# A change to a kernel

A Trainium2 kernel in raw Bass. Each change is traced through the code before it is run; then its result is given, and at the end why.

## The inputs

From the reference program:

~~~python
kernel_name = 'mk_gnn_preln_d4_gnn_r16_358d30'
~~~

The reference program's inputs, by name, type and shape:

~~~text
x: float32 [3125, 64]
src: int32 [100000]
dst: int32 [100000]
edge_attr_64: float32 [100000, 64]
L0_gnn_Ws: float32 [4, 64, 256]
L0_gnn_attn_l: float32 [4, 4, 64]
L0_gnn_attn_r: float32 [4, 4, 64]
L0_gnn_gat_bias: float32 [4, 256]
L0_gnn_h_bias: float32 [64]
L1_gnn_msg_W1: float32 [192, 128]
L1_gnn_msg_b1: float32 [128]
L1_gnn_msg_W2: float32 [128, 64]
L1_gnn_msg_b2: float32 [64]
L1_gnn_node_W1: float32 [128, 128]
L1_gnn_node_b1: float32 [128]
L1_gnn_node_W2: float32 [128, 64]
L1_gnn_node_b2: float32 [64]
L1_gnn_ln_scale: float32 [64]
L1_gnn_ln_offset: float32 [64]
L2_gnn_Wl: float32 [3, 64, 64]
L2_gnn_Wr: float32 [3, 64, 64]
L2_gnn_b: float32 [3, 64]
L2_gnn_gamma: float32 [3, 64]
L2_gnn_beta: float32 [3, 64]
L2_gnn_Wp: float32 [64, 192]
L2_gnn_bp: float32 [64]
L3_gnn_W: float32 [64, 64]
L3_gnn_b: float32 [64]
~~~

## The kernel

This version passes the check below. Parts that the changes do not touch are left out, as marked.

~~~python
from contextlib import ExitStack
import numpy as np
import concourse.bass as bass
from concourse import mybir
from concourse.alu_op_type import AluOpType as ALU
f32 = mybir.dt.float32
bf16 = mybir.dt.bfloat16
f16 = mybir.dt.float16
i32 = mybir.dt.int32
ACT = mybir.ActivationFunctionType
AX = mybir.AxisListType
N, E, D = 3125, 100000, 64
P = 125
T = N // P
GT = 5
NG = T // GT
ROWLEN = P
NROW = E // ROWLEN
HALF = NROW // 2
BLK = 4
NBLK = E // BLK
CH = 8
BPC = CH // BLK
HEADS = 4
L0, L2 = 4, 3
HID = 128
KEYCAP = 4095
KEYMUL = 4096
FAR = -1.0e30
MAXG = E // CH + (E // P) // CH + 3 * T + 2
AW = HEADS * (D + 1)
ROW0 = D + 1 + HEADS + 1
WIN = 784
WT, WP = 7, 112
BANK = 512
EXACT = 2048
RING = 5
PASSES = L2 + 1
def build(nc, x_in, src_in, dst_in, attr_in, W0, al0, ar0, gb0, hb0, mW1, mb1, mW2, mb2, nW1, nb1,
          nW2, nb2, lnS, lnO, Wl2, Wr2, b2_, gam2, bet2, Wp2, bp2, W3, b3, out):
    ctx = ExitStack()
    with ctx:
        def sb(name, shape, dt=f32):
            return ctx.enter_context(nc.sbuf_tensor(name, shape, dt))
        def pb(name, shape):
            return ctx.enter_context(nc.psum_tensor(name, shape, f32))
        def sem(name):
            return ctx.enter_context(nc.semaphore(name))
        def dram(name, shape, dt=f32):
            return nc.dram_tensor(name, shape, dt, kind="Internal").ap()
        starts_d = dram("starts_d", [N + 1], i32)
        keys_d = dram("keys_d", [N])
        meta_d = dram("meta_d", [N, 4], i32)
        rec_d = dram("rec_d", [MAXG, P, CH + BPC], i32)
        tab0_d = dram("tab0_d", [N + 1, ROW0])
        tab1_d = dram("tab1_d", [N + 1, HID + 1])
        tab2_d = dram("tab2_d", [N + 1, D])
        hist_d = dram("hist_d", [64 * 64, 1])
        cnt_d = dram("cnt_d", [L0 * WIN, N], f16)
        invd_d = dram("invd_d", [N])
        ident = sb("ident", [128, 128])
        ones = sb("ones", [1, 128])
        tail_end = sb("tail_end", [1, 1], i32)
        nodeid = sb("nodeid", [P, T])
        nodeid_i = sb("nodeid_i", [P, T], i32)
# ... lines 66 to 76 left out
        def share(part, parts, shape, dt=f32):
            words = int(np.prod(shape)) if dt in (f32, i32) else (int(np.prod(shape)) + 1) // 2
            lo = at[part]
            at[part] = lo + words
            assert at[part] <= 23620, (part, at[part])
            v = arena[0:parts, lo:lo + words]
            v = v if dt == f32 else v.bitcast(dt)[:, 0:int(np.prod(shape))]
            names = ["a", "b", "c"][:len(shape)]
            if len(shape) > 1:
                v = v.rearrange(f"p ({' '.join(names)}) -> p {' '.join(names)}", **dict(zip(names, shape)))
            return v
# ... lines 88 to 127 left out
        idx = sb("idx", [P, 2, CH + BPC], i32)
        rows = sb("rows", [P, 2, CH, HID + 1])
        zz = sb("zz", [P, CH + 1, HEADS])
        pz = sb("pz", [P, CH + 1, HEADS])
        pe = sb("pe", [P, CH + 1, HEADS])
        mnew = sb("mnew", [P, HEADS])
        acc = sb("acc", [P, HEADS, D + 1])
        prod = share("first", P, [CH, HEADS, D + 1])
        rsave = sb("rsave", [P, HEADS])
        ids8 = sb("ids8", [P, CH])
        wofs = sb("wofs", [P, 1])
        iota_w_i = share("first", P, [WIN], i32)
        iota_w = share("first", P, [WIN], f16)
# ... lines 141 to 164 left out
        OHC = NROW // T
# ... lines 166 to 202 left out
        WL = sb("WL", [D, L0 + 1, 2 * HEADS])
# ... lines 204 to 208 left out
        def bank(b, parts=128, n=1):
            return ps[0:parts, b * BANK:(b + n) * BANK]
        firsts_ps = bank(0, P, 2).rearrange("p (b c) -> p b c", b=2)[:, :, 0:HALF]
        acc_ps = bank(0, P)[:, 0:AW].rearrange("p (h d) -> p h d", h=HEADS)
        ctT_ps = bank(1, WP).bitcast(f16)[:, 0:WT * 128].rearrange("p (k c) -> p k c", k=WT)
        cnt_ps = bank(2, P, 2).rearrange("p (b c) -> p b c", b=2)[:, :, 0:WIN // 2]
# ... lines 215 to 269 left out
        s_rows = sem("rows_ready")
        s_free = sem("rows_free")
        s_z = sem("scores_ready")
        s_p = sem("probs_ready")
        s_u = sem("tile_sums_ready")
        s_uTp = sem("sums_transposed")
# ... lines 276 to 289 left out
        s_mm = sem("group_product_made")
        s_mms = sem("group_product_copied")
        s_mm2 = sem("group_second_product_made")
        s_mm2s = sem("group_second_product_used")
        s_bn = sem("features_centered")
        s_bns = sem("feature_deviation_made")
        s_scale = sem("feature_scale_made")
        s_hTall = sem("features_normed")
        s_stage = sem("layer_weights_staged")
        s_tab1 = sem("message_table_made")
        s_tab2 = sem("sum_tables_made")
        s_land1 = [sem(f"message_rows_landed{i}") for i in range(2)]
        s_at = sem("edge_features_staged")
        s_atTp = sem("edge_features_transposed")
        s_atT = sem("edge_transpose_copied")
        s_pre = sem("node_parts_staged")
        s_hidp = sem("hidden_made")
        s_hid = sem("hidden_rectified")
        s_msg = sem("messages_made")
        s_msgu = sem("messages_used")
        s_oh = sem("one_hots_made")
        s_hist = sem("counts_made")
        s_histo = sem("counts_summed")
        s_histst = sem("counts_stored")
        s_deg = sem("counts_gathered")
        s_srcc = sem("senders_loaded")
        s_out = sem("output_ready")
        s_own = sem("tile_begun")
        s_ones = sem("one_hots_of_chunk_made")
        s_prod = sem("weighted_rows_made")
        s_accp = sem("weighted_rows_summed")
        s_cnt = sem("window_counted")
        s_cntu = sem("one_hots_used")
        s_cb = sem("counts_copied")
        s_ctTp = sem("window_counts_transposed")
        s_ctT = sem("window_transpose_copied")
        s_cntst = sem("window_counts_stored")
        s_dense = sem("count_bound_made")
        s_invd = sem("inverse_degrees_made")
        s_invst = sem("inverse_degrees_stored")
        s_invb = sem("inverse_degrees_spread")
        s_parts = sem("feature_parts_made")
        s_ring = [sem(f"counts_landed{i}") for i in range(RING)]
        s_ringf = sem("counts_tile_used")
        s_aggp = sem("sums_in_psum")
        s_aggT = sem("sums_copied")
        s_fstart = sem("features_ready_to_transpose")
        s_trall = sem("features_transposed_all")
        s_hTc = sem("features_transpose_kept")
        s_y = sem("layer_product_made")
        s_yc = sem("layer_product_kept")
        s_back = sem("features_back_by_node")
        s_backc = sem("new_table_rows_copied")
        s_xd = sem("layer_added_to_x")
        s_aggtr = sem("gathered_sums_transposed")
        s_outst = sem("output_stored")
        MAXC = MAXG - 1
        def wait_reg(eng, sem_, value):
            eng.wait_ge(sem_, value).then_inc(s_gate, 1)
        def is_dense(eng):
            return eng.value_load(dense_i[0:1, 0:1], min_val=0, max_val=1)
        def chunk_range(eng, t):
            lo = eng.value_load(cs_i[0:1, bass.ds(t, 1)], min_val=0, max_val=MAXC)
            hi = eng.value_load(cs_i[0:1, bass.ds(t + 1, 1)], min_val=1, max_val=MAXC)
            return lo, hi
        def chunk_count(eng):
            return eng.value_load(cs_i[0:1, T:T + 1], min_val=2, max_val=MAXC)
        block = ctx.enter_context(nc.Block())
        @block.sync
        def _(eng):
            with nc.allow_non_contiguous_dma("the receivers of every 125th edge, and node records"):
                eng.dma_start(firsts_i[:, :], dst_in.rearrange("(k m) -> m k", m=ROWLEN)[0:1, :])\
                   .then_inc(s_first, 16)
                for l in range(L0):
                    eng.dma_start(W0k[:, l, :, :], W0[l].rearrange("k (h d) -> k h d", h=HEADS)).then_inc(s_w0, 16)
                    for hh in range(2):
                        eng.dma_start(W0s[hh * D:(hh + 1) * D, l, :, :],
                                      W0[l].rearrange("k (a b d) -> k b a d", a=2, b=2)[:, hh]).then_inc(s_w0, 16)
                eng.dma_start(alr[:, 0, :, :, :], al0.unsqueeze(0).to_broadcast([D, L0, HEADS, D])).then_inc(s_w0, 16)
                eng.dma_start(alr[:, 1, :, :, :], ar0.unsqueeze(0).to_broadcast([D, L0, HEADS, D])).then_inc(s_w0, 16)
# ... lines 370 to 406 left out
                eng.dma_start(tab0_d[N:N + 1, 0:D + 1], padrow[:, 0:D + 1]).then_inc(s_pad, 16)
                eng.dma_start(tab0_d[N:N + 1, D + 1:ROW0],
                              padrow[:, HID + 1:HID + 2 + HEADS]).then_inc(s_pad, 16)
                eng.dma_start(tab1_d[N:N + 1, :], padrow[:, 0:HID + 1]).then_inc(s_pad, 16)
# ... lines 411 to 420 left out
                def load_index(c, b):
                    eng.dma_start(idx[:, b, :], rec_d[bass.ds(c, 1)].rearrange("o p c -> (o p) c"))\
                       .then_inc(s_idx[b], 16)
                def relay_pass(k, landed, per_chunk):
                    with eng.Fori(0, pairs) as n:
                        following = eng.snap((n + 1) % pairs)
                        for b in range(2):
                            eng.wait_ge(landed[b], (k * pairs + n + 1) * 16 * per_chunk).then_inc(s_rows, 1)
                            load_index(following * 2 + b, b)
# ... lines 430 to 450 left out
        def _(eng):
# ... lines 452 to 500 left out
            def scatter_table(table, width, k):
                for t in range(T):
                    eng.indirect_dma_start(out=table, out_offset=bass.IndirectOffsetOnAxis(ap=perm[:, t:t + 1], axis=0),
                                           in_=tab[:, t, 0:width], in_offset=None).then_inc(s_tabst, 16)
                wait_reg(eng, s_tabst, (k + 1) * 16 * T)
            attr_blocks = attr_in.rearrange("(k m) d -> k (m d)", m=BLK)
            def gather_pass(k, table, width, landed, edges=False):
                with eng.Fori(0, pairs) as n:
                    for b in range(2):
                        eng.wait_ge(s_idx[b], (k * pairs + n + 1) * 16)
                        wait_reg(eng, s_free, (k * pairs + n) * 2 + b + 1)
                        for s in range(CH):
                            eng.indirect_dma_start(out=rows[:, b, s, 0:width], out_offset=None, in_=table,
                                                   in_offset=bass.IndirectOffsetOnAxis(ap=idx[:, b, s:s + 1], axis=0))\
                               .then_inc(landed[b], 16)
# ... lines 516 to 521 left out
            with eng.Fori(0, L0) as layer:
                wait_reg(eng, s_tabr, (layer + 1) * T)
                scatter_table(tab0_d, ROW0, layer)
                gather_pass(layer, tab0_d, ROW0, s_land)
            eng.wait_ge(s_tab1, 2)
            scatter_table(tab1_d, HID + 1, L0)
# ... lines 528 to 537 left out
                    for t in range(T):
                        b = t % RING
                        wait_reg(eng, s_ringf, layer * T + (t + 1))
                        eng.indirect_dma_start(out=cring[:, b, :], out_offset=None, in_=cnt_d,
                                               in_offset=bass.IndirectOffsetOnAxis(ap=perm[:, t:t + 1], axis=0))\
                           .then_inc(s_ring[b], 16)
            with eng.If(dense == 0):
                with eng.Fori(0, PASSES) as layer:
                    wait_reg(eng, s_tab2, layer + 1)
                    scatter_table(tab2_d, D, layer + (L0 + 1))
                    gather_pass(layer + (L0 + 1), tab2_d, D, s_land)
            eng.wait_ge(s_out, 1)
            for t in range(T):
                eng.indirect_dma_start(out=out, out_offset=bass.IndirectOffsetOnAxis(ap=perm[:, t:t + 1], axis=0),
                                       in_=x[:, t, :], in_offset=None).then_inc(s_outst, 16)
            eng.wait_ge(s_outst, 16 * T)
        @block.scalar
        def _(eng):
            def deviations(k):
                eng.wait_ge(s_var, k)
                eng.activation(std[:, :], stat[:, :], ACT.Sqrt).then_inc(s_std, 1)
            deviations(1)
            for g in range(NG):
                j = slice(g * GT, (g + 1) * GT)
                eng.wait_ge(s_itr, g + 1)
                eng.activation(tr5[0:D, :, :], tr_ps[0:D, :, 0:P], ACT.Copy).then_inc(s_itrs, 1)
                eng.wait_ge(s_imm, g + 1)
                eng.activation(tab[:, j, D + 1:D + 1 + HEADS], mm_ps[:, :, 0:HEADS], ACT.Copy)
                eng.activation(er[:, j, :], mm_ps[:, :, HEADS:2 * HEADS], ACT.Copy)
                eng.drain().then_inc(s_tabr, GT)
            def tile_rest(layer, t):
                done = layer * T + t + 1
                eng.wait_ge(s_hn, done)
                eng.activation(hs[:, :], hn_ps, ACT.Copy).then_inc(s_hs, 1)
                eng.activation(tab[:, bass.ds(t, 1), 0:D].rearrange("p o d -> p (o d)"), hn_ps, ACT.Copy)
                eng.wait_ge(s_hTp, done)
                eng.activation(hT[:, :], hT_ps, ACT.Copy).then_inc(s_hT, 1)
                eng.wait_ge(s_elr, done)
                eng.activation(tab[:, bass.ds(t, 1), D + 1:D + 1 + HEADS].rearrange("p o d -> p (o d)"),
                               elr_ps[:, 0:HEADS], ACT.Copy)
                eng.activation(er[:, bass.ds(t, 1), :].rearrange("p o d -> p (o d)"),
                               elr_ps[:, HEADS:2 * HEADS], ACT.Copy)
                eng.drain().then_inc(s_tabr, 1)
                eng.wait_ge(s_cntst, done * 16)
                eng.wait_ge(s_ctTp, done)
                eng.activation(ctT, ctT_ps[:, :, 0:P], ACT.Copy).then_inc(s_ctT, 1)
                eng.wait_ge(s_ctT, done)
                eng.dma_start(cnt_d[bass.ds(layer * WIN, WIN), bass.ds(t * P, P)].rearrange("(k p) i -> p k i", p=WP),
                              ctT).then_inc(s_cntst, 16)
            eng.wait_ge(s_cs, 1)
            chunks = chunk_count(eng)
            with eng.Fori(0, L0) as layer:
                with eng.Fori(0, T) as t:
                    lo, hi = chunk_range(eng, t)
                    done = layer * T + t + 1
                    eng.wait_ge(s_z, layer * chunks + lo + 1)
                    eng.activation(pe[:, :, :], pz[:, :, :], ACT.Exp).then_inc(s_p, 1)
                    with eng.If(t > 0):
                        tile_rest(layer, eng.snap((t + (T - 1)) % T))
                    with eng.Fori(lo + 1, hi) as c:
                        eng.wait_ge(s_z, layer * chunks + c + 1)
                        eng.activation(pe[:, :, :], pz[:, :, :], ACT.Exp).then_inc(s_p, 1)
                    eng.wait_ge(s_cnt, done)
                    eng.activation(cb.rearrange("p (b c) -> p b c", b=2), cnt_ps, ACT.Copy).then_inc(s_cb, 1)
                    eng.wait_ge(s_uTp, done)
                    eng.activation(uT[:, :, :], uT_ps, ACT.Copy).then_inc(s_uT, 1)
                tile_rest(layer, T - 1)
            eng.wait_ge(s_wTp, 1)
            eng.activation(wT[:, :, :], wT_ps, ACT.Copy).then_inc(s_wT, 1)
            deviations(2)
            for g in range(NG):
                j = slice(g * GT, (g + 1) * GT)
                eng.wait_ge(s_tr, g + 1)
                eng.activation(tr5[0:D, :, :], tr_ps[0:D, :, 0:P], ACT.Copy).then_inc(s_trs, 1)
                eng.wait_ge(s_mm, g + 1)
                eng.activation(tab[:, j, 0:HID], mm_ps, ACT.Copy).then_inc(s_mms, 1)
            eng.drain().then_inc(s_tab1, 1)
            with eng.Fori(0, T) as t:
                lo, hi = chunk_range(eng, t)
                with eng.Fori(lo, hi) as c:
                    eng.wait_ge(s_rows, chunks * L0 + c + 1)
                    eng.activation(at_s[:, :, :], attr[:, bass.ds(c % 2, 1), :, :].rearrange("p o s d -> p (o s) d"),
                                   ACT.Copy).then_inc(s_at, 1)
                    eng.wait_ge(s_atTp, c + 1)
                    eng.activation(atT[:, :, :], atT_ps, ACT.Copy).then_inc(s_atT, 1)
                    for q in range(2):
                        eng.wait_ge(s_hidp, c * 2 + q + 1)
                        eng.activation(hidT[:, q, :, :], hid_ps[q], ACT.Relu).then_inc(s_hid, 1)
            eng.wait_ge(s_w1, 16 * 13)
            for g in range(NG):
                eng.wait_ge(s_tr, NG + g + 1)
                eng.activation(tr5[:, :, :], tr_ps[:, :, 0:P], ACT.Copy).then_inc(s_trs, 1)
                eng.wait_ge(s_mm, NG + g + 1)
                eng.activation(zT5[:, :, :], mmT_ps[:, :, 0:P], ACT.Relu, bias=nb1c[:, 0:1]).then_inc(s_mms, 1)
            deviations(3)
            deviations(4)
            eng.wait_ge(s_trall, 1)
            eng.activation(hTall, tiles_ps[0:D, :, 0:P], ACT.Copy).then_inc(s_hTc, 1)
            dense = is_dense(eng)
            def gathered_sums(k):
                with eng.If(dense == 0):
                    eng.wait_ge(s_aggtr, k)
                    eng.activation(aggT[0:D, :].rearrange("p (t n) -> p t n", n=P), tiles_ps[0:D, :, 0:P], ACT.Copy)\
                       .then_inc(s_aggT, 1)
            with eng.Fori(0, L2) as layer:
# ... lines 643 to 648 left out
                eng.wait_ge(s_scale, layer + 1)
                eng.activation(hTall, yT, ACT.Relu, bias=bnst[:, 6:7], scale=bnst[:, 5:6]).then_inc(s_hTall, 1)
                eng.wait_ge(s_back, layer + 1)
                eng.activation(tab[:, :, 0:D], tiles_ps[0:P, :, 0:D], ACT.Copy).then_inc(s_backc, 1)
            deviations(5)
            eng.wait_ge(s_trall, 2)
            eng.activation(hTall, tiles_ps[0:D, :, 0:P], ACT.Copy).then_inc(s_hTc, 1)
            deviations(6)
            gathered_sums(PASSES)
        @block.tensor
        def _(eng):
            eng.wait_ge(s_firstf, 1)
            eng.wait_ge(s_const, 1)
            for b in range(2):
                last = eng.matmul(firsts_ps[:, b, :], ones[0:1, 0:P], firsts[0:1, b * HALF:(b + 1) * HALF],
                                  start=True, stop=True)
            last.then_inc(s_firstp, 1)
            eng.wait_ge(s_WL, 1)
            eng.wait_ge(s_h, 1)
            for g in range(NG):
                if g:
                    eng.wait_ge(s_tabr, g * GT)
                for j in range(GT):
                    last = eng.transpose(tr_ps[0:D, j, 0:P], h[:, g * GT + j, :], ident[0:P, 0:P])
                last.then_inc(s_itr, 1)
                eng.wait_ge(s_itrs, g + 1)
                for j in range(GT):
                    last = eng.matmul(mm_ps[:, j, 0:2 * HEADS], tr5[0:D, j, :], WL[:, 0, :], start=True, stop=True)
                last.then_inc(s_imm, 1)
            eng.wait_ge(s_cs, 1)
            chunks = chunk_count(eng)
            eng.wait_ge(s_tabr, T)
            def sum_chunk(c):
                wait_reg(eng, s_prod, c + 1)
                for k in range(CH):
                    last = eng.matmul(acc_ps, ident[0:P, 0:P], prod[:, k, :, :], start=(k == 0), stop=(k == CH - 1))
                last.then_inc(s_accp, 1)
                wait_reg(eng, s_ones, c + 1)
                for k in range(CH):
                    for b in range(2):
                        last = eng.matmul(cnt_ps[:, b, :], ident16[0:P, 0:P],
                                          onehot[:, k, b * (WIN // 2):(b + 1) * (WIN // 2)],
                                          start=False, stop=False, skip_group_check=True)
                last.then_inc(s_cntu, 1)
            def tile_rest(layer, t):
                done = layer * T + t + 1
                wait_reg(eng, s_uT, done)
                wl = W0s[:, bass.ds(layer, 1), :, :].rearrange("p o k d -> p (o k) d")
                eng.matmul(hn_ps, uT[:, 0, :], wl[:, 0, :], start=True, stop=False)
                eng.matmul(hn_ps, uT[:, 1, :], wl[:, 1, :], start=False, stop=False)
                eng.matmul(hn_ps, ident[0:P, 0:P], gbs[:, bass.ds(layer, 1), :].rearrange("p o d -> p (o d)"),
                           start=False, stop=True).then_inc(s_hn, 1)
                wait_reg(eng, s_hs, done)
                eng.transpose(hT_ps, hs[:, :], ident[0:P, 0:P]).then_inc(s_hTp, 1)
                wait_reg(eng, s_hT, done)
                eng.matmul(elr_ps, hT[:, :], WL[:, bass.ds(layer + 1, 1), :].rearrange("p o d -> p (o d)"),
                           start=True, stop=True).then_inc(s_elr, 1)
                wait_reg(eng, s_cb, done + 1)
                for k in range(WT):
                    last = eng.transpose(ctT_ps[:, k, 0:P], cb[:, k * WP:(k + 1) * WP], ident16[0:P, 0:P])
                last.then_inc(s_ctTp, 1)
            with eng.Fori(0, L0) as layer:
                with eng.Fori(0, T) as t:
                    done = layer * T + t + 1
                    lo, hi = chunk_range(eng, t)
                    wait_reg(eng, s_own, done)
                    own = tab[:, bass.ds(t, 1), 0:D + 1].to_broadcast([P, HEADS, D + 1])
                    eng.matmul(acc_ps, ident[0:P, 0:P], own, start=True, stop=True).then_inc(s_accp, 1)
                    wait_reg(eng, s_cb, done)
                    for b in range(2):
                        eng.matmul(cnt_ps[:, b, :], ident16[0:P, 0:P], zeros16[:, 0:WIN // 2], start=True, stop=False,
                                   skip_group_check=True)
                    with eng.If(t > 0):
                        tile_rest(layer, eng.snap((t + (T - 1)) % T))
                    with eng.Fori(lo, hi) as c:
                        sum_chunk(layer * chunks + c)
                    for b in range(2):
                        last = eng.matmul(cnt_ps[:, b, :], ident16[0:P, 0:P], zeros16[:, 0:WIN // 2], start=False, stop=True,
# ... lines 727 to 759 left out
            with eng.Fori(0, T) as t:
                lo, hi = chunk_range(eng, t)
                wait_reg(eng, s_oh, t + 1)
                for k in range(OHC):
                    last = eng.matmul(hist_ps, oh[:, 0, k, :], oh[:, 1, k, :], start=(k == 0), stop=(k == OHC - 1))
                last.then_inc(s_hist, 1)
                with eng.Fori(lo, hi) as c:
                    wait_reg(eng, s_at, c + 1)
                    for k in range(CH // 2):
# ... lines 769 to 801 left out
            def transpose_features(k):
                eng.wait_ge(s_h, 2 + k)
                for t in range(T):
                    last = eng.transpose(tiles_ps[0:D, t, 0:P], h[:, t, :], ident[0:P, 0:P])
                last.then_inc(s_trall, 1)
                eng.wait_ge(s_hTc, k)
# ... lines 808 to 859 left out
        def _(eng):
            V = nc.vector
# ... lines 862 to 878 left out
            for t in range(T):
                V.tensor_scalar(wide[:, 0:ROWLEN], drows[:, t, :], nodeid[:, t:t + 1], 0.0, ALU.is_lt, ALU.add,
                                accum_out=pf[0][:, t:t + 1])
                V.drain()
            V.scalar_tensor_tensor(pf[1][:, :], krow[:, :], float(ROWLEN), pf[0][:, :], ALU.mult, ALU.add)
            V.drain()
            V.tensor_copy(start_i[:, :], pf[1][:, :]).then_inc(s_start, 2)
# ... lines 886 to 891 left out
            V.drain()
            V.scalar_tensor_tensor(pf[4][:, :], pf[2][:, :], float(-BLK), pf[3][:, :], ALU.mult, ALU.add)
            V.drain()
            V.tensor_scalar(pi[1][:, :], pf[4][:, :], float(BLK - 1), None, ALU.add)
            V.drain()
            V.tensor_scalar(pi[2][:, :], pi[1][:, :], 2, None, ALU.logical_shift_right)
            V.drain()
            V.tensor_scalar(pf[0][:, :], pi[2][:, :], float(KEYCAP), float(KEYMUL), ALU.min, ALU.mult)
            V.tensor_scalar(pi[1][:, :], pi[2][:, :], 1.0, None, ALU.add)
            V.drain()
# ... lines 902 to 916 left out
            V.tensor_copy(perm[:, :], meta[:, :, 0]).then_inc(s_perm, 1)
            V.tensor_copy(tab[:, :, ROW0 - 1], meta[:, :, 0])
            V.tensor_scalar(pi[0][:, :], meta[:, :, 1], 2, None, ALU.logical_shift_right)
            V.tensor_copy(pf[1][:, :], meta[:, :, 1])
# ... lines 921 to 927 left out
            V.drain().then_inc(s_nch, 1)
            V.scalar_tensor_tensor(edge_cur[:, :, 1], edge_cur[:, :, 0], float(-BLK), pf[1][:, :], ALU.mult, ALU.add)
            V.scalar_tensor_tensor(edge_cur[:, :, 2], edge_cur[:, :, 0], float(-BLK), pf[2][:, :], ALU.mult, ALU.add)
            V.memset(cs_a[:, 0:1], 0.0)
            V.memset(cs_b[:, 0:1], 0.0)
# ... lines 933 to 951 left out
            V.drain().then_inc(s_cs, 1)
            chunks = chunk_count(eng)
            V.sem_inc(s_recfree, 2)
            with eng.Fori(0, T) as t:
                lo, hi = chunk_range(eng, t)
                V.tensor_copy(cur[:, :], edge_cur[:, bass.ds(t, 1), :].rearrange("p o c -> p (o c)"))
                with eng.Fori(lo, hi) as c:
                    bix = blk_ix[:, bass.ds(c % 2, 1), :].rearrange("p o c -> p (o c)")
                    raw = raw_src[:, bass.ds(c % 2, 1), :].rearrange("p o c -> p (o c)")
# ... lines 961 to 965 left out
                    V.drain()
                    V.scalar_tensor_tensor(vmask[:, 1, :], iota8[:, :], cur[:, 2:3], vmask[:, 0, :], ALU.is_lt, ALU.mult)
                    eng.wait_ge(s_recfree, c + 1)
                    wait_reg(eng, s_rawrdy, c + 1)
                    V.drain()
                    V.scalar_tensor_tensor(prod[:, 0, 0, 0:CH], raw, float(-N), vmask[:, 1, :], ALU.add, ALU.mult)
                    V.tensor_tensor(cur[:, :], cur[:, :], step3[:, :], ALU.add)
                    V.tensor_copy(rec[:, CH:CH + BPC], bix)
                    V.drain()
                    V.tensor_scalar(rec[:, 0:CH], prod[:, 0, 0, 0:CH], float(N), None, ALU.add)
                    V.drain().then_inc(s_recm, 1)
            eng.wait_ge(s_w0, 16 * (3 * L0 + 4))
            V.memset(WL[:, :, :], 0.0)
            V.drain()
            for k in range(2):
                for l in range(L0):
                    V.tensor_tensor(sq[0:D, 0:HEADS, :], W0k[:, l, :, :], alr[:, k, l, :, :], ALU.mult)
                    V.drain()
                    V.tensor_reduce(WL[:, l, k * HEADS:(k + 1) * HEADS], sq[0:D, 0:HEADS, :], AX.X, ALU.add)
# ... lines 985 to 987 left out
            def normed(k, inp, outp, relu):
                V.tensor_reduce(stat[:, :], inp[:, :, :], AX.X, ALU.add)
                V.drain()
                V.tensor_scalar(stat[:, :], stat[:, :], 1.0 / D, None, ALU.mult)
                V.drain()
                V.tensor_tensor(xc[:, :, :], inp[:, :, :], stat[:, :].unsqueeze(2).to_broadcast([P, T, D]), ALU.subtract)
                V.drain()
                V.tensor_tensor(sq[:, :, :], xc[:, :, :], xc[:, :, :], ALU.mult)
                V.drain()
                V.tensor_reduce(stat[:, :], sq[:, :, :], AX.X, ALU.add)
                V.drain()
                V.tensor_scalar(stat[:, :], stat[:, :], 1.0 / D, 1e-5, ALU.mult, ALU.add).then_inc(s_var, 1)
                eng.wait_ge(s_std, k)
                V.reciprocal(rstd[:, :], std[:, :])
                V.drain()
                V.tensor_tensor(sq[:, :, :], xc[:, :, :], rstd[:, :].unsqueeze(2).to_broadcast([P, T, D]), ALU.mult)
                V.drain()
                if relu:
                    V.tensor_scalar(outp[:, :, :], sq[:, :, :], 0.0, None, ALU.max)
                else:
                    V.tensor_copy(outp[:, :, :], sq[:, :, :])
                V.drain()
            eng.wait_ge(s_x, 16 * T)
            normed(1, x, h, True)
            V.tensor_copy(tab[:, :, 0:D], h[:, :, :])
            V.memset(tab[:, :, D:D + 1], 1.0)
            V.memset(wofs[:, :], 0.0)
            V.drain().then_inc(s_h, 1)
            V.sem_inc(s_free, 2)
            V.sem_inc(s_cntu, 1)
            V.sem_inc(s_cb, 1)
            V.sem_inc(s_cntst, 16)
            with eng.Fori(0, L0) as layer:
                wait_reg(eng, s_tabr, (layer + 1) * T)
                with eng.Fori(0, T) as t:
                    lo, hi = chunk_range(eng, t)
                    own = tab[:, bass.ds(t, 1), :].rearrange("p o c -> p (o c)")
                    er_t = er[:, bass.ds(t, 1), :].rearrange("p o c -> p (o c)")
                    V.drain()
                    V.tensor_tensor(mnew[:, :], own[:, D + 1:D + 1 + HEADS], er_t, ALU.add)
                    V.memset(acc[:, :, :], 0.0)
                    V.memset(rsave[:, :], 0.0)
                    V.drain().then_inc(s_own, 1)
                    V.scalar_tensor_tensor(zz[:, CH, :], mnew[:, :], 0.2, mnew[:, :], ALU.mult, ALU.max)
                    V.drain()
                    with eng.Fori(lo, hi) as c:
                        eng.wait_ge(s_rows, layer * chunks + c + 1)
                        R = rows[:, bass.ds(c % 2, 1), :, :].rearrange("p o s c -> p (o s) c")
                        V.tensor_tensor(zz[:, 0:CH, :], R[:, :, D + 1:D + 1 + HEADS],
                                        er_t.unsqueeze(1).to_broadcast([P, CH, HEADS]), ALU.add)
                        V.drain()
                        V.scalar_tensor_tensor(zz[:, 0:CH, :], zz[:, 0:CH, :], 0.2, zz[:, 0:CH, :], ALU.mult, ALU.max)
                        V.drain()
                        V.tensor_reduce(mnew[:, :], zz[:, :, :].rearrange("p s h -> p h s"), AX.X, ALU.max)
                        V.drain()
                        V.tensor_tensor(pz[:, :, :], zz[:, :, :], mnew[:, :].unsqueeze(1).to_broadcast([P, CH + 1, HEADS]),
                                        ALU.subtract).then_inc(s_z, 1)
                        V.drain()
                        V.tensor_copy(zz[:, CH, :], mnew[:, :])
                        eng.wait_ge(s_p, layer * chunks + c + 1)
                        V.tensor_tensor(acc[:, :, :], acc[:, :, :],
                                        rsave[:, :].unsqueeze(2).to_broadcast([P, HEADS, D + 1]), ALU.mult)
                        V.drain()
                        eng.wait_ge(s_accp, c + (layer * chunks + layer * T + t + 1))
                        V.tensor_tensor(acc[:, :, :], acc[:, :, :], acc_ps, ALU.add)
                        V.tensor_copy(rsave[:, :], pe[:, CH, :])
                        V.tensor_tensor(prod, R[:, :, 0:D + 1].unsqueeze(2).to_broadcast([P, CH, HEADS, D + 1]),
                                        pe[:, 0:CH, :].unsqueeze(3).to_broadcast([P, CH, HEADS, D + 1]), ALU.mult)
                        V.tensor_scalar(ids8[:, :], R[:, :, ROW0 - 1], wofs[:, 0:1], None, ALU.add).then_inc(s_free, 1)
                        V.drain().then_inc(s_prod, 1)
                        eng.wait_ge(s_cntu, c + (layer * chunks + 1))
                        for k in range(CH):
                            last = V.tensor_scalar(onehot[:, k, :], iota_w, ids8[:, k:k + 1], None, ALU.is_equal)
                        last.then_inc(s_ones, 1)
                    V.drain()
                    V.tensor_tensor(acc[:, :, :], acc[:, :, :],
                                    rsave[:, :].unsqueeze(2).to_broadcast([P, HEADS, D + 1]), ALU.mult)
                    V.drain()
                    eng.wait_ge(s_accp, hi + (layer * chunks + layer * T + t + 1))
                    V.tensor_tensor(acc[:, :, :], acc[:, :, :], acc_ps, ALU.add)
                    V.drain()
                    V.reciprocal(rden[:, :], acc[:, :, D])
                    V.drain()
                    V.tensor_tensor(u[:, :, :], acc[:, :, 0:D], rden[:, :].unsqueeze(2).to_broadcast([P, HEADS, D]),
                                    ALU.mult).then_inc(s_u, 1)
                V.tensor_scalar(wofs[:, :], wofs[:, :], float(-WIN), None, ALU.add)
                V.drain()
            eng.wait_ge(s_tabr, (L0 + 1) * T)
            V.tensor_tensor(x[:, :, :], x[:, :, :], tab[:, :, 0:D], ALU.add)
            V.drain()
            V.tensor_tensor(x[:, :, :], x[:, :, :], hbb[:, :].unsqueeze(1).to_broadcast([P, T, D]), ALU.add)
            V.drain()
            normed(2, x, h, True)
            V.tensor_copy(cat[:, :, 0:D], h[:, :, :])
            V.memset(tab[:, :, HID:HID + 1], 1.0)
            V.drain().then_inc(s_h, 1)
            eng.wait_ge(s_w1, 16 * 13)
            for g in range(NG):
                j = slice(g * GT, (g + 1) * GT)
                eng.wait_ge(s_mm2, g + 1)
                V.tensor_tensor(Bn[:, j, :], mm2_ps, b1b[:, :].unsqueeze(1).to_broadcast([P, GT, HID]), ALU.add)\
                 .then_inc(s_mm2s, 1)
            eng.wait_ge(s_srcc, 16)
            V.tensor_scalar(hilo_i[:, 0, :], srcs_i[:, :], 6, None, ALU.logical_shift_right)
# ... lines 1092 to 1096 left out
            with eng.Fori(0, T) as t:
                lo, hi = chunk_range(eng, t)
                hl = hilo[:, :, bass.ds(t * OHC, OHC)]
                for k in range(2):
# ... lines 1101 to 1105 left out
                with eng.Fori(lo, hi) as c:
                    wait_reg(eng, s_rows, chunks * L0 + c + 1)
                    R = rows[:, bass.ds(c % 2, 1), :, :].rearrange("p o s c -> p (o s) c")
                    for q in range(2):
# ... lines 1110 to 1112 left out
                    V.drain()
                    eng.wait_ge(s_at, c + 1).then_inc(s_free, 1)
                    for q in range(2):
                        eng.wait_ge(s_msg, c * 2 + q + 1)
# ... lines 1117 to 1119 left out
                        V.scalar_tensor_tensor(msgs[:, q, :, :], msgs[:, q, :, :], 0.0,
                                               real[:, q::2].unsqueeze(2).to_broadcast([P, CH // 2, D]), ALU.max, ALU.mult)
                    V.drain()
                    V.tensor_reduce(msum[:, :], msgs[:, :, :, :].rearrange("p q k d -> p d (q k)"), AX.X, ALU.add)
# ... lines 1124 to 1138 left out
            normed(3, y, y, False)
            V.tensor_tensor(y[:, :, :], y[:, :, :], lnSb[:, :].unsqueeze(1).to_broadcast([P, T, D]), ALU.mult)
            V.tensor_tensor(x[:, :, :], x[:, :, :], h[:, :, :], ALU.add)
            V.drain()
# ... lines 1143 to 1157 left out
            def sum_pass(k):
                with eng.Fori(0, T) as t:
                    lo, hi = chunk_range(eng, t)
                    V.memset(macc[:, :], 0.0)
                    with eng.Fori(lo, hi) as c:
                        eng.wait_ge(s_rows, chunks * k + c + 1)
                        R = rows[:, bass.ds(c % 2, 1), :, :].rearrange("p o s c -> p (o s) c")
                        V.tensor_reduce(msum[:, :], R[:, :, 0:D].rearrange("p s d -> p d s"), AX.X, ALU.add)\
                         .then_inc(s_free, 1)
                        V.drain()
                        V.tensor_tensor(macc[:, :], macc[:, :], msum[:, :], ALU.add)
# ... lines 1169 to 1173 left out
            def sums(k, scaled):
                with eng.If(dense == 1):
# ... lines 1176 to 1184 left out
                    if scaled:
                        V.tensor_tensor(aggT, allT_ps, invd_b, ALU.mult).then_inc(s_aggT, 1)
                    else:
                        V.tensor_copy(aggT, allT_ps).then_inc(s_aggT, 1)
                with eng.If(dense == 0):
                    V.memset(aggT[D:2 * D, :], 0.0)
                    sum_pass(k + (L0 + 1))
                    if scaled:
                        V.tensor_tensor(agg[:, :, :], agg[:, :, :], invd[:, :].unsqueeze(2).to_broadcast([P, T, D]),
                                        ALU.mult)
                    V.drain().then_inc(s_parts, 1)
            eng.wait_ge(s_invb, 16)
            with eng.Fori(0, L2) as layer:
# ... lines 1198 to 1206 left out
                V.drain()
                V.tensor_scalar(bnst[:, 0:1], bnst[:, 0:1], 1.0 / N, None, ALU.mult)
                V.drain()
                V.tensor_scalar(yT[:, :, :], yT[:, :, :], bnst[:, 0:1], None, ALU.subtract)
                V.drain()
                V.tensor_tensor_reduce(out=aggT[0:D, :], in0=yT[:, :, :].rearrange("p t n -> p (t n)"),
                                       in1=yT[:, :, :].rearrange("p t n -> p (t n)"), scale=1.0, scalar=0.0,
                                       op0=ALU.mult, op1=ALU.add, accum_out=bnst[:, 3:4])
                V.drain()
                V.tensor_scalar(bnst[:, 1:2], bnst[:, 3:4], 1.0 / N, 1e-5, ALU.mult, ALU.add).then_inc(s_bn, 1)
                eng.wait_ge(s_bns, layer + 1)
                V.reciprocal(bnst[:, 7:8], bnst[:, 2:3])
                V.drain()
                V.tensor_tensor(bnst[:, 5:6], bnst[:, 7:8], bnc[:, 1, bass.ds(layer, 1)], ALU.mult)
                V.tensor_copy(bnst[:, 6:7], bnc[:, 2, bass.ds(layer, 1)])
                V.drain().then_inc(s_scale, 1)
# ... lines 1223 to 1238 left out
            V.drain()
            V.tensor_tensor(tab[:, :, 0:D], y[:, :, :], dinv[:, :].unsqueeze(2).to_broadcast([P, T, D]), ALU.mult)
            V.tensor_scalar(stat[:, :], deg[:, :], 1.0, None, ALU.add)
            V.drain().then_inc(s_tab2, 1)
            V.reciprocal(rstd[:, :], stat[:, :])
            V.drain()
            V.tensor_tensor(rstd[:, :], rstd[:, :], dinv[:, :], ALU.mult)
            V.drain()
            sums(L2, False)
            eng.wait_ge(s_y, L2 + 2)
            V.tensor_tensor(y[:, :, :], tab[:, :, 0:D], tiles64_ps, ALU.add)
            V.drain()
            V.tensor_tensor(y[:, :, :], y[:, :, :], rstd[:, :].unsqueeze(2).to_broadcast([P, T, D]), ALU.mult)
            V.drain()
            V.tensor_tensor(x[:, :, :], x[:, :, :], y[:, :, :], ALU.add).then_inc(s_out, 1)
_INS = ['x', 'src', 'dst', 'edge_attr_64', 'L0_gnn_Ws', 'L0_gnn_attn_l', 'L0_gnn_attn_r', 'L0_gnn_gat_bias',
# ... lines 1255 to 1257 left out
def kernel(**inputs):
# ... lines 1259 to 1262 left out
    for name in _INS:
        a = np.ascontiguousarray(inputs[name])
        arrays[f"in_{name}_dram"] = a
        args.append(nc.dram_tensor(f"in_{name}_dram", a.shape, mybir.dt.from_np(a.dtype), kind="ExternalInput").ap())
    args.append(nc.dram_tensor("out_0_dram", [N, D], f32, kind="ExternalOutput").ap())
# ... lines 1268 to 1271 left out
~~~

## The check

Each version is built for the chip and then run in the instruction-level simulator with its race detector on. The run must end, and the outputs must be finite and agree with the reference within bounds. A version can fail by a data race, a semaphore race, a deadlock, NaN or inf, wrong values, a read of memory that it has not written, or a refusal by the build. The simulator fills memory that was never written with NaN and refuses most reads of bytes that still belong to an earlier tile. The race detector takes semaphore waits and drains, with what follows from them, as order. Queue order serves between TensorE's matmuls and transposes, except in the row-tile case below; on another engine it does not order a compute instruction's write after an earlier compute instruction's read, whatever the distance. It also counts as data races, when nothing orders them, two engines on one PSUM bank and 32-partition quadrant, reads included; two matmuls from different row tiles of one tiling mode into one bank and quadrant; and two Pool instructions in which different Q7 cores both read or both write the same 16 partitions, the cores being counted from each operand's start partition. A wait on an engine's compute instruction covers its earlier compute instructions. Most reads of SBUF or PSUM bytes last written under another tensor's name are refused, padding included.

## Change 1, to the kernel above

~~~diff
--- before.py
+++ after.py
@@ -32,6 +32,7 @@
 ROW0 = D + 1 + HEADS + 1
 WIN = 784
 WT, WP = 7, 112
+ASL = 2
 BANK = 512
 EXACT = 2048
 RING = 5
@@ -317,6 +318,7 @@
         s_own = sem("tile_begun")
         s_ones = sem("one_hots_of_chunk_made")
         s_prod = sem("weighted_rows_made")
+        s_proda = sem("last_slots_weighted")
         s_accp = sem("weighted_rows_summed")
         s_cnt = sem("window_counted")
         s_cntu = sem("one_hots_used")
@@ -565,6 +567,17 @@
                 eng.activation(tab[:, j, D + 1:D + 1 + HEADS], mm_ps[:, :, 0:HEADS], ACT.Copy)
                 eng.activation(er[:, j, :], mm_ps[:, :, HEADS:2 * HEADS], ACT.Copy)
                 eng.drain().then_inc(s_tabr, GT)
+            def exp_chunk(layer, t, c):
+                eng.wait_ge(s_z, layer * chunks + c + 1)
+                eng.activation(pe[:, :, :], pz[:, :, :], ACT.Exp)
+                eng.drain().then_inc(s_p, 1)
+                eng.wait_ge(s_accp, c + (layer * chunks + layer * T + t + 1))
+                for s in range(CH - ASL, CH):
+                    for hh in range(HEADS):
+                        last = eng.activation(prod[:, s, hh, :],
+                                              rows[:, bass.ds(c % 2, 1), s, 0:D + 1].rearrange("p o c -> p (o c)"),
+                                              ACT.Copy, scale=pe[:, s, hh:hh + 1])
+                last.then_inc(s_proda, 1)
             def tile_rest(layer, t):
                 done = layer * T + t + 1
                 eng.wait_ge(s_hn, done)
@@ -590,13 +603,11 @@
                 with eng.Fori(0, T) as t:
                     lo, hi = chunk_range(eng, t)
                     done = layer * T + t + 1
-                    eng.wait_ge(s_z, layer * chunks + lo + 1)
-                    eng.activation(pe[:, :, :], pz[:, :, :], ACT.Exp).then_inc(s_p, 1)
+                    exp_chunk(layer, t, lo)
                     with eng.If(t > 0):
                         tile_rest(layer, eng.snap((t + (T - 1)) % T))
                     with eng.Fori(lo + 1, hi) as c:
-                        eng.wait_ge(s_z, layer * chunks + c + 1)
-                        eng.activation(pe[:, :, :], pz[:, :, :], ACT.Exp).then_inc(s_p, 1)
+                        exp_chunk(layer, t, c)
                     eng.wait_ge(s_cnt, done)
                     eng.activation(cb.rearrange("p (b c) -> p b c", b=2), cnt_ps, ACT.Copy).then_inc(s_cb, 1)
                     eng.wait_ge(s_uTp, done)
@@ -681,6 +692,8 @@
             def sum_chunk(c):
                 wait_reg(eng, s_prod, c + 1)
                 for k in range(CH):
+                    if k == CH - ASL:
+                        wait_reg(eng, s_proda, c + 1)
                     last = eng.matmul(acc_ps, ident[0:P, 0:P], prod[:, k, :, :], start=(k == 0), stop=(k == CH - 1))
                 last.then_inc(s_accp, 1)
                 wait_reg(eng, s_ones, c + 1)
@@ -1035,6 +1048,8 @@
                         R = rows[:, bass.ds(c % 2, 1), :, :].rearrange("p o s c -> p (o s) c")
                         V.tensor_tensor(zz[:, 0:CH, :], R[:, :, D + 1:D + 1 + HEADS],
                                         er_t.unsqueeze(1).to_broadcast([P, CH, HEADS]), ALU.add)
+                        V.tensor_tensor(acc[:, :, :], acc[:, :, :],
+                                        rsave[:, :].unsqueeze(2).to_broadcast([P, HEADS, D + 1]), ALU.mult)
                         V.drain()
                         V.scalar_tensor_tensor(zz[:, 0:CH, :], zz[:, 0:CH, :], 0.2, zz[:, 0:CH, :], ALU.mult, ALU.max)
                         V.drain()
@@ -1042,22 +1057,21 @@
                         V.drain()
                         V.tensor_tensor(pz[:, :, :], zz[:, :, :], mnew[:, :].unsqueeze(1).to_broadcast([P, CH + 1, HEADS]),
                                         ALU.subtract).then_inc(s_z, 1)
-                        V.drain()
+                        eng.wait_ge(s_accp, c + (layer * chunks + layer * T + t + 1))
+                        V.tensor_tensor(acc[:, :, :], acc[:, :, :], acc_ps, ALU.add)
+                        V.tensor_scalar(ids8[:, :], R[:, :, ROW0 - 1], wofs[:, 0:1], None, ALU.add)
                         V.tensor_copy(zz[:, CH, :], mnew[:, :])
                         eng.wait_ge(s_p, layer * chunks + c + 1)
-                        V.tensor_tensor(acc[:, :, :], acc[:, :, :],
-                                        rsave[:, :].unsqueeze(2).to_broadcast([P, HEADS, D + 1]), ALU.mult)
-                        V.drain()
-                        eng.wait_ge(s_accp, c + (layer * chunks + layer * T + t + 1))
-                        V.tensor_tensor(acc[:, :, :], acc[:, :, :], acc_ps, ALU.add)
                         V.tensor_copy(rsave[:, :], pe[:, CH, :])
-                        V.tensor_tensor(prod, R[:, :, 0:D + 1].unsqueeze(2).to_broadcast([P, CH, HEADS, D + 1]),
-                                        pe[:, 0:CH, :].unsqueeze(3).to_broadcast([P, CH, HEADS, D + 1]), ALU.mult)
-                        V.tensor_scalar(ids8[:, :], R[:, :, ROW0 - 1], wofs[:, 0:1], None, ALU.add).then_inc(s_free, 1)
-                        V.drain().then_inc(s_prod, 1)
+                        V.tensor_tensor(prod[:, 0:CH - ASL],
+                                        R[:, 0:CH - ASL, 0:D + 1].unsqueeze(2).to_broadcast([P, CH - ASL, HEADS, D + 1]),
+                                        pe[:, 0:CH - ASL, :].unsqueeze(3).to_broadcast([P, CH - ASL, HEADS, D + 1]), ALU.mult)\
+                         .then_inc(s_prod, 1)
                         eng.wait_ge(s_cntu, c + (layer * chunks + 1))
                         for k in range(CH):
                             last = V.tensor_scalar(onehot[:, k, :], iota_w, ids8[:, k:k + 1], None, ALU.is_equal)
+                            if k == 1:
+                                eng.wait_ge(s_proda, layer * chunks + c + 1).then_inc(s_free, 1)
                         last.then_inc(s_ones, 1)
                     V.drain()
                     V.tensor_tensor(acc[:, :, :], acc[:, :, :],
~~~

### Trace

**Step 1. The hunks.**
1. `ASL = 2`: slots 6 and 7 of `CH = 8`.
2. New semaphore `s_proda`.
3. ScalarE `exp_chunk`: Exp, then a drain carrying `s_p`, a wait on `s_accp`, and 8 Copy activations. These read `rows` and `pe` and write `prod[:, 6:8]`. The last increments `s_proda`.
4. ScalarE calls `exp_chunk` for `lo` and for `lo+1..hi`.
5. TensorE waits on `s_proda >= c+1` before `k == 6`.
6. VectorE: `acc *= rsave` moves to the chunk's start.
7. VectorE: the drain after the `pz` subtract is removed, and so is the drain that carried `s_prod`. `acc += acc_ps` and `ids8` move up. `prod` shrinks to slots 0..5 and carries `s_prod`. `s_free` moves onto a wait for `s_proda` after `k == 1`.

**Step 2. Semaphore counts.** Take tile 0 with `lo = 0, hi = 2`. `s_accp` gets 1 for the own-row matmul and 1 per chunk.
- Layer 0, t=0, c=0: ScalarE waits for `0+0+0+0+1 = 1`, the own matmul. At c=1 it waits for 2, chunk 0's sum.
- At t=1, c=2 it waits for 4: two own matmuls plus chunks 0 and 1.
- The last chunk, at layer 3, t=24, `c = chunks-1`, waits for `4*chunks + 99`. That is 100 own matmuls plus `4*chunks - 1` sums, which agrees.

`s_proda` rises once per chunk. TensorE's argument is `layer * chunks + c`, so both waiters use the same value. `s_free` still rises once per chunk.

**Step 3. Is there a cycle?** At t>0, ScalarE's `exp_chunk(lo)` needs tile t's own matmul. That matmul needs only `s_own`, which VectorE raises before its chunk loop, and it precedes TensorE's `tile_rest`. So ScalarE increments `s_proda` before either engine enters `tile_rest`. VectorE's `s_proda` wait depends on `s_z` and `s_accp` of the same chunk, both already met. TensorE's `s_ones` wait comes after `s_accp` is raised. No cycle forms.

**Step 4. ScalarE's new operands.** The output `prod[:, s, hh, :]` is fp32 SBUF [125, 65]. The input is SBUF [125, 65], and the scale is a [125, 1] pointer operand. The Trainium skill, "ScalarE: Activation LUTs", allows scale as a per-partition pointer operand. The lines that decide whether the builder accepts one with Copy are not printed.

The accesses are ordered as follows:
- The read of `pe` as scale follows `eng.drain().then_inc(s_p, 1)`.
- The write of `prod[:, 6:8]` over TensorE's reads of the previous chunk is ordered by the `s_accp` wait.
- The read of `rows` follows `s_z`, which follows VectorE's `s_rows` wait.
- The refill of `rows` waits on `s_free`, now gated by `s_proda`. VectorE's own reads of `R` for `ids8` and `prod` come before that gate with no drain between them. `s_free` rides on a wait instruction behind them, so this ordering is doubtful and is kept for step 8.
- The next Exp overwrites `pe`. It follows `s_z` of chunk c+1, which follows VectorE's `s_proda` wait and three drains, so the order holds.

**Step 5. Does the arithmetic of `acc` survive?** In both versions chunk c computes `acc = acc*rsave + acc_ps`, with `rsave` taken from chunk c-1, and then renews `rsave`. In the new order, the multiply is followed by `V.drain()` before the add. The add of chunk c and the multiply of chunk c+1 have no drain between them. The same is true of the `rsave` copy and the multiply that reads it. Between them stands `eng.wait_ge(s_proda, ...)`, which concerns ScalarE and follows `s_z` (before the add), and `s_cntu >= c+1`, which belongs to chunk c-1's one-hots. The `s_rows` wait for c+1 follows `s_free` of chunk c-1. None of these covers the add of chunk c, so the removed `V.drain().then_inc(s_prod, 1)` leaves two read-after-write pairs with distance as their only order. The values are right if executed in order.

**Step 6. The drain removed after the subtract.** The old lines were:
`V.tensor_tensor(pz..., zz[:, :, :], mnew..., ALU.subtract).then_inc(s_z, 1)`, `V.drain()`, `V.tensor_copy(zz[:, CH, :], mnew[:, :])`.
The subtract reads all nine slots of `zz`, including `zz[:, 8, :]`, and the copy writes `zz[:, 8, :]`. What orders that write after that read now?

The new sequence between them is:
- `eng.wait_ge(s_accp, ...)`
- the `acc` add
- the `ids8` op

At layer 0, t=0, c=0 the wait is `s_accp >= 1`. The own matmul raises it, and that matmul followed `s_own`, raised before the subtract was issued. This wait therefore says nothing about the subtract's completion. For c=1 it is chunk 0's sum, again earlier than chunk 1's subtract.

The wait that would cover it is `eng.wait_ge(s_p, ...)`, since `s_p` follows `s_z`, but it stands one line after the copy. By the check's rule, queue order on VectorE does not order a write after an earlier read, whatever the distance, so the two intervening instructions do not help. The pair is an unordered write-after-read on `zz[:, CH, :]` in the first chunk of the first tile, on every schedule.

**Step 7. The other neighbours in that hunk.**
- `ids8` is written at chunk c after the one-hot reads of chunk c-1, and three drains lie between them, so this is closed.
- `ids8` is read as a pointer scalar by the one-hots with no drain after its write. The `s_p` wait covers only up to the subtract. Three instructions intervene. The Trainium skill, "VectorE: DVE Perf Modes", reports that one intervening op removed such stale reads on the chip, but the check names only waits and drains as order. This pair comes later than the one in step 6.
- `rsave` is written after the multiply's read, with drains between them.
- `acc_ps` in bank 0 is read by the add, and TensorE's next write waits on `s_prod`. That increment sits on a later VectorE instruction, and such a wait covers the earlier ones, so it is closed.
- `prod[:, 0:6]` is written after the `s_accp` wait, and it is disjoint from ScalarE's slots.
- The lines of `gather_pass` after the row gathers are left out and are not relied on.

**Step 8. Ranking.** There is no deadlock, no count mismatch and no new space. The race on `zz[:, CH, :]` is met at layer 0, tile 0, chunk 0, on every schedule. It comes before the possible races on `ids8`, on `rows` through `s_free`, and on `acc` and `rsave`, which are of the same class. A refusal of Copy with a pointer scale would come earlier, but no printed line shows one. The forecast is that the version builds and fails by a data race.

Verdict before the run: it fails with a data race (chance of passing: 4 in 100).

### Result

The version failed with a data race.

~~~text
RaceCondition: Single-core race (core 0)
WRITE(zz) without proper synchronization with prior op READ(zz) which is DVE instruction #1018, but this WRITE is only synchronized with DVE instructions through #1017.
Prior Instruction I-3575 : DVE TensorTensor out=[dt.float32@pz_set:[[36, 125], [1, 36]]] in=[dt.float32@zz_set:[[36, 125], [1, 36]], dt.float32@mnew_set:[[4, 125], [0, 9], [1, 4]]] op=AluOpType.subtract  update:S[scores_ready]++1
Current Instruction I-3595 : DVE TensorCopy out=[dt.float32@zz_set+32:[[36, 125], [1, 4]]] in=[dt.float32@mnew_set:[[4, 125], [1, 4]]] 
~~~

## Trying a fix

Step 6 found it: the write of `zz` (+32, I-3595) follows the subtract's read (#1018, I-3575), while it is synchronized only through #1017. The copy belongs behind the `s_p` wait. Steps 5, 7 and 8 name `acc`, `rsave`, `ids8` and `rows`; one drain after `prod` orders all four.

~~~diff
--- before.py
+++ after.py
@@ -1061,6 +1061,6 @@
                         V.tensor_tensor(acc[:, :, :], acc[:, :, :], acc_ps, ALU.add)
                         V.tensor_scalar(ids8[:, :], R[:, :, ROW0 - 1], wofs[:, 0:1], None, ALU.add)
+                        eng.wait_ge(s_p, layer * chunks + c + 1)
                         V.tensor_copy(zz[:, CH, :], mnew[:, :])
-                        eng.wait_ge(s_p, layer * chunks + c + 1)
                         V.tensor_copy(rsave[:, :], pe[:, CH, :])
                         V.tensor_tensor(prod[:, 0:CH - ASL],
@@ -1068,4 +1068,5 @@
                                         pe[:, 0:CH - ASL, :].unsqueeze(3).to_broadcast([P, CH - ASL, HEADS, D + 1]), ALU.mult)\
                          .then_inc(s_prod, 1)
+                        V.drain()
                         eng.wait_ge(s_cntu, c + (layer * chunks + 1))
                         for k in range(CH):
~~~

`s_p` follows the Exp, which waited for the subtract's `s_z`, so the copy is ordered after the read. The drain completes `ids8`, `acc`, `rsave` and the VectorE reads of `R` before the one-hots, the next chunk and `s_free`. No count, space or wait cycle changes. The remaining risk is a fault hidden so far in ScalarE's new copies into `prod` or in a left-out line; it weighs less than the closed pairs. Chance of passing: 86 in 100.

The patched version passed the check.

The run confirms that the two hunks together clear the reported race and leave no other that the check finds; the patched version was not run on a chip. The moved copy cures the fault. The added drain takes back a removed drain in each chunk; `s_prod` stays on the `prod` instruction. No run tested either hunk alone, so the drain is not proven necessary.

## Why change 1 failed

The deciding rule comes from the check's description: outside TensorE, queue order does not order a compute instruction's write after an earlier compute instruction's read, at any distance. In the original kernel the `V.drain()` after the subtract gave that order.

The Trainium skill, "VectorE: DVE Perf Modes", measures stale data for a same-engine read after a write. How this write after a read would fare on a chip was not run.

The trace in hindsight. Step 6 decided it.

Step 3 is false in "before either engine enters `tile_rest`". That holds for ScalarE alone: TensorE enters it after the own-row matmul and the `s_cb` wait, and waits on `s_proda` only in `sum_chunk`. Its conclusion, no cycle, holds.

The runs settle step 4's doubt: Copy with a pointer scale builds and passes.

The other pairs, from steps 5, 7 and 8, were not reported, so whether they would be flagged was not run. In the patched version the drain after `prod` stands between both sides of each: before the one-hots read `ids8`, before the next chunk's `acc` multiply reads `acc` and `rsave`, and before the wait that carries `s_free`.

To carry over. When a change removes a drain on VectorE, or on another engine that is not TensorE, or reorders instructions around it, list each buffer read before that point and written after it, and each written before it and read or written after. Check that a drain, or a wait that follows from the earlier instruction's completion, still stands between the two.
